# A change to a kernel

A Trainium2 kernel in raw Bass. Each change is traced through the code before it is run; then its result is given, and at the end why.

## The inputs

From the reference program:

~~~python
kernel_name = 'mk_xattn_seq_d2_seqx_r4_294ca2'
~~~

The reference program's inputs, by name, type and shape:

~~~text
x: float32 [16, 112, 320]
ctx_768: float32 [16, 375, 192]
L0_xattn_Wq: float32 [320, 320]
L0_xattn_Wk: float32 [192, 320]
L0_xattn_Wv: float32 [192, 320]
L0_xattn_Wq_ca: float32 [4, 320]
L0_xattn_Wk_ca: float32 [192, 320]
L0_xattn_Wv_ca: float32 [192, 320]
L0_xattn_Wout: float32 [320, 320]
L0_xattn_b_out: float32 [320]
L1_xattn_Wq: float32 [320, 320]
L1_xattn_Wk: float32 [192, 320]
L1_xattn_Wv: float32 [192, 320]
L1_xattn_Wo: float32 [320, 320]
L1_xattn_bo: float32 [320]
~~~

## The kernel

This version passes the check below. Parts that the changes do not touch are left out, as marked.

~~~python
from contextlib import ExitStack
import concourse.bass as bass
from concourse import mybir
F32 = mybir.dt.float32
F32R = mybir.dt.float32r
ALU = mybir.AluOpType
ACT = mybir.ActivationFunctionType
AX = mybir.AxisListType.X
B, SQ, HID = 16, 112, 320
SK, CAD, NTOK = 375, 192, 4
SKE = SK - NTOK
SKP = SK + 1
H0, D0 = 8, 40
H1, D1 = 20, 16
KC, NKC = 125, 3
P = 128
# ... lines 17 to 24 left out
C_WO0 = C_WO1 + 3 * HID
C_ALL = C_WO0 + 3 * HID
SLOTS, LAG, GROUP = 7, 2, 4
# ... lines 28 to 53 stand in the diff
        if i < SLOT_L1 and t < B:
            SCORED[t, i] = (0, t, i)
        elif i >= SLOT_L1 and t >= 1:
            SCORED[t, i] = (1, t - 1, i - SLOT_L1)
GROUPS = list(SCORED.values())
NUMBER = {g: n for n, g in enumerate(GROUPS)}
def filled(name, b):
    return AT[name, b] + 1
# ... lines 62 to 81 stand in the diff
        def sb(name, shape, dt=F32):
            return ctx.enter_context(nc.sbuf_tensor(name, shape, dt))
        def sem(name):
            return ctx.enter_context(nc.semaphore(name))
# ... lines 86 to 88 left out
        stage = sb("stage", [P, 4, NKC, SKP])
        PT = arena[:, 0:2688].rearrange("p (s k n) -> p s k n", s=2, k=NKC)
# ... lines 91 to 94 left out
        k0_stack = sb("k0_stack", [P, H0, SKP], F32R)
        k1_stack = [sb(f"k1_stack{i}", [P, H1 // 2, SKP], F32R) for i in range(2)]
        v0 = sb("v0", [P, NKC, H0 * 64])
        v1 = [sb(f"v1_{i}", [P, NKC, H1 * 32]) for i in range(2)]
        ctx_raw = sb("ctx_raw", [P, 2, SKP])
        ctx_hi = [sb(f"ctx_hi{i}", [P, 2, SKP], F32R) for i in range(2)]
        ctx_lo = [sb(f"ctx_lo{i}", [P, SKP], F32R) for i in range(2)]
        x_raw = sb("x_raw", [P, 3, SQ])
        x_hi = sb("x_hi", [P, 3, SQ], F32R)
# ... lines 104 to 110 stand in the diff
        o0T = sb("o0T", [P, 4, SQ])
        o1T = sb("o1T", [P, G1, SQ])
        hn0 = sb("hn0", [SQ, HID])
        hn1 = sb("hn1", [SQ, HID])
        x1 = sb("x1", [SQ, HID])
        x1b = [sb(f"x1b{i}", [SQ, HID]) for i in range(2)]
# ... lines 117 to 120 left out
        gst = sb("gst", [96, HID], F32R)
# ... lines 122 to 131 left out
        negmax = sb("negmax", [SQ, 2, GROUP])
# ... lines 133 to 140 left out
        p3T = sb("p3T", [96, SQ], F32R)
# ... lines 142 to 149 left out
        g_hi, g_lo = (v1[i][:, 0:2, :].rearrange("p k n -> p (k n)").rearrange("p (m n) -> p m n", m=4)
# ... lines 151 to 164 left out
        bankS = ctx.enter_context(nc.psum_tensor("bankS", [P, 2, 512], F32))
        bankST = ctx.enter_context(nc.psum_tensor("bankST", [P, NKC, 512], F32))
        bankO = ctx.enter_context(nc.psum_tensor("bankO", [P, 512], F32))
        bankX = [ctx.enter_context(nc.psum_tensor(f"bankX{i}", [P, 512], F32)) for i in range(2)]
        bank_mT = bankO[0:GROUP, 0:SQ]
        gq_banks = [bankST[:, 2, :], bankO[:, :], bankS[:, 0, :], bankS[:, 1, :]]
        g_banks = [bankST[:, 0, :], bankST[:, 1, :], bankST[:, 2, :], bankO[:, :]]
# ... lines 172 to 174 left out
        bd_loaded = sem("bd_loaded")
        bias_loaded = sem("bias_loaded")
        const_loaded = sem("const_loaded")
# ... lines 178 to 183 stand in the diff
        gq_done = sem("gq_done")
        gq_drained = sem("gq_drained")
        g_done = sem("g_done")
        g_rounded = sem("g_rounded")
        g_split = sem("g_split")
        g_stored = sem("g_stored")
        g_loaded = sem("g_loaded")
# ... lines 191 to 198 left out
        max_done = sem("max_done")
        mT_done = sem("mT_done")
        mT_copied = sem("mT_copied")
# ... lines 202 to 208 stand in the diff
        unit_filled = sem("unit_filled")
        bank_drained = [sem(f"bank_drained{i}") for i in range(2)]
        k1_rounded = sem("k1_rounded")
# ... lines 212 to 218 left out
        x_split = sem("x_split")
        ctx_split = sem("ctx_split")
# ... lines 221 to 233 left out
        out_stored = [sem(f"out_stored{i}") for i in range(2)]
# ... lines 235 to 247 left out
        def _(sp):
# ... lines 249 to 254 left out
            def load_x(b):
                if b > 0:
                    sp.wait_ge(x_split, b)
                    sp.wait_ge(ca_split, b)
                    sp.wait_ge(unit_filled, filled("W2", b - 1))
                sp.dma_start(x_raw[:, :, :].rearrange("p c q -> p (c q)").unsqueeze(1), xT_cols[:, b:b + 1, :])\
                    .then_inc(x_loaded, 16)
                sp.dma_start(ca_raw[:, :].unsqueeze(1), caS_cols[:, b:b + 1, :]).then_inc(ca_loaded, 16)
            def load_ctx(b):
                if b > 0:
                    sp.wait_ge(ctx_split, b)
                sp.dma_start(ctx_raw[:, :, :].rearrange("p c n -> p (c n)").unsqueeze(1), ctx_cols[:, b:b + 1, :])\
                    .then_inc(ctx_loaded, 16)
            def load_xp(b):
                if b > 0:
                    sp.wait_ge(xb_ready, b)
                    sp.wait_ge(unit_filled, filled("PV2", b - 1))
                sp.dma_start(xp[:, :].unsqueeze(1), xp_cols[:, b:b + 1, :]).then_inc(xp_loaded, 16)
            def stack_k0(b, rs):
                if b == 0:
                    sp.wait_ge(zeroed, 4)
                else:
                    sp.wait_ge(st_done, NUMBER[0, b - 1, 1] + 1)
                sp.wait_ge(bank_drained[bank("K0_2", b)], drained("K0_2", b))
                for r in rs:
                    nch = 3 if r < 2 else 2
                    for part, src in enumerate((k0_lo, k0_hi, k0_hi)):
                        to = D0 * part
                        sp.dma_start(k0_stack[to:to + D0, r:r + 3 * (nch - 1) + 1:3, :].bitcast(F32),
                                     src[D0 * r:D0 * r + D0, 0:nch, :]).then_inc(k0_stacked, 16)
            def stack_k1(b, rs):
                if b == 0:
                    sp.wait_ge(zeroed, 4)
                elif b >= 2:
                    sp.wait_ge(st_done, NUMBER[1, b - 2, G1 - 1] + 1)
                sp.wait_ge(bank_drained[bank("K1_2", b)], drained("K1_2", b))
                for r in rs:
                    for dst, src in k1_moves(b, r):
                        sp.dma_start(dst, src).then_inc(k1_stacked[b % 2], 16)
            sp.dma_start(cst[:, :], consts).then_inc(const_loaded, 16)
            sp.dma_start(bd[:, :, :], bd96).then_inc(bd_loaded, 16)
# ... lines 296 to 299 left out
            sp.dma_start(caT_sb[:, :, :], caT).then_inc(w_ca_loaded, 16)
            sp.dma_start(wca, w_ca).then_inc(w_ca_loaded, 16)
            load_xp(0)
            load_weights(4)
            load_weights(3)
            sp.wait_ge(w_split, 2)
            sp.dma_start(wqT_sb, wqT).then_inc(w_qT_loaded, 16)
            load_weights(2)
            sp.dma_start(bias_sb[:, :, :], bias).then_inc(bias_loaded, 16)
# ... lines 309 to 341 stand in the diff
        def _(pool):
            def rounded(hi, src):
                rows, cols = src.shape
                return nc.gpsimd.tensor_tensor(hi, src, one[0:rows, :].broadcast_to((rows, cols)), ALU.mult)
            def split_ca(b):
                pool.wait_ge(ca_loaded, 16 * (b + 1))
                if b > 0:
                    pool.wait_ge(unit_filled, filled("S2_1", b - 1))
                rounded(ca_st[:, :], ca_raw[:, :]).then_inc(pool_chain, 1)
                pool.wait_ge(pool_chain, 5 * b + 1)
                nc.gpsimd.tensor_tensor(ca_st[32:64, :], ca_raw[32:64, :], ca_st[32:64, :].bitcast(F32),
                                        ALU.subtract).then_inc(ca_split, 1)
            def split_x(b):
                pool.wait_ge(x_loaded, 16 * (b + 1))
                pool.wait_ge(ca_split, b + 1)
                if b > 0:
                    pool.wait_ge(unit_filled, filled("q0", b - 1))
                rounded(x_hi[:, :, :].rearrange("p c q -> p (c q)"),
                        x_raw[:, :, :].rearrange("p c q -> p (c q)")).then_inc(pool_chain, 1)
                pool.wait_ge(pool_chain, 5 * b + 2)
                nc.gpsimd.tensor_tensor(x_lo[:, :, :], x_raw[:, 0:2, :], x_hi[:, 0:2, :].bitcast(F32),
                                        ALU.subtract).then_inc(pool_chain, 1)
                pool.wait_ge(pool_chain, 5 * b + 3)
                nc.gpsimd.tensor_tensor(x_hi[64:128, 2, :], x_raw[64:128, 2, :],
                                        x_hi[64:128, 2, :].bitcast(F32), ALU.subtract).then_inc(x_split, 1)
# ... lines 367 to 388 left out
            def normalise2(b):
                pool.wait_ge(rsum2_done, b + 1)
                pool.wait_ge(w2_expanded if b == 0 else ctx_split, b + 1)
                nc.gpsimd.tensor_tensor(prob2[0:SQ], prob2[0:SQ],
                                        rsum2[:, :].unsqueeze(2).broadcast_to((SQ, H0, SQ)),
                                        ALU.mult).then_inc(prob2_ready, 1)
# ... lines 395 to 410 left out
            def stack_k1(b, rs):
                if b >= 2:
                    pool.wait_ge(st_done, NUMBER[1, b - 2, G1 - 1] + 1)
                pool.wait_ge(bank_drained[bank("K1_2", b)], drained("K1_2", b))
                for r in rs:
                    for dst, src in k1_moves(b, r):
                        pool.dma_start(dst, src).then_inc(k1_stacked_pool[b % 2], 16)
            nc.gpsimd.memset(qn[:, :].bitcast(F32), 0.0).then_inc(zeroed, 1)
            pool.wait_ge(const_loaded, 16)
            split_ca(0)
            split_x(0)
            split_ctx(0)
            expand_w2(0)
            for tile in (k0_stack, *k1_stack):
# ... lines 425 to 448 stand in the diff
                        nc.gpsimd.memset(v1[i][:, :, :].rearrange("p k (h d) -> p k h d", d=32)[:, :, :, D1:D1 + 1],
# ... lines 450 to 455 stand in the diff
                if t + 2 < B:
                    split_ca(t + 2)
                    split_x(t + 2)
        @block.scalar
        def _(act):
            def round_weights(i):
                act.wait_ge(w_loaded[i], 16)
                nc.scalar.activation(weight_part(i, WH), raw_weights[i], ACT.Copy).then_inc(w_rounded, 1)
# ... lines 464 to 469 left out
            def exps(g):
                layer, b, k = g
                n = NUMBER[g]
                dst = PT[:, n % 2]
                act.wait_ge(st_done, n + 1)
                if n >= 2:
                    act.wait_ge(pv_done, n - 1)
                if layer == 0:
                    nc.scalar.activation(dst[0:KC, 0:2, :], bankST[0:KC, 0:2, 0:GROUP * SQ], ACT.Exp)
                    nc.scalar.activation(dst[0:KC - NTOK, 2, :], bankST[0:KC - NTOK, 2, 0:GROUP * SQ], ACT.Exp)\
                        .then_inc(exp_done, 1)
                else:
                    nc.scalar.activation(dst[0:KC], bankST[0:KC, :, 0:GROUP * SQ], ACT.Exp).then_inc(exp_done, 1)
            def place_m(g):
                layer, b, k = g
                n = NUMBER[g]
                src = mT[:, n % MT_BUFS, :].bitcast(F32)
# ... lines 487 to 496 stand in the diff
                for h in range(4 * half, 4 * half + 4):
                    last = nc.scalar.activation(prob2[0:SQ, h, :], X[0:SQ, (h % 4) * SQ:(h % 4 + 1) * SQ], ACT.Exp,
                                                bias=negmax2[:, h:h + 1], accum_out=sum2[:, h:h + 1])
                last.then_inc(bank_drained[bank(f"S2_{half}", b)], 1)
            def unit(name, b):
                X = bankX[bank(name, b)]
                free = bank_drained[bank(name, b)]
# ... lines 504 to 510 left out
                if kind == "S3":
                    act.wait_ge(bank_drained[bank("S3", b)], drained("S3", b))
# ... lines 513 to 544 left out
                elif kind == "q0":
                    if b == 0:
                        act.wait_ge(zeroed, 1)
                    dst = qn[:, 0:H0 * 120].rearrange("p (h a d) -> p h a d", h=H0, a=3)[:, :, 0:3:2, :]
                    src = X[0:SQ, 0:HID].rearrange("p (h d) -> p h d", h=H0).unsqueeze(2)
                    nc.scalar.activation(dst, src.broadcast_to((SQ, H0, 2, D0)), ACT.Copy, scale=SCALE0)\
                        .then_inc(q0_rounded, 1)
                elif kind == "q1":
                    dst = qn[:, :].rearrange("p (h a d) -> p h a d", h=H1, a=4)[:, :, 0:3:2, :]
                    src = X[0:SQ, 0:HID].rearrange("p (h d) -> p h d", h=H1).unsqueeze(2)
                    nc.scalar.activation(dst, src.broadcast_to((SQ, H1, 2, D1)), ACT.Copy, scale=SCALE1)\
                        .then_inc(q1_rounded, 1)
                elif kind == "q0T":
                    if b >= 1:
                        act.wait_ge(st_done, NUMBER[0, b - 1, i] + 1)
                    nc.scalar.activation(q0T[0:M_ROW0, 4 * i:4 * i + 4, :].rearrange("p h q -> p (h q)"),
# ... lines 561 to 570 stand in the diff
                    nc.scalar.activation(w2s[:, :], X[0:96, 0:SQ], ACT.Copy, scale=SCALE0).then_inc(w2_rounded, 1)
                elif kind == "T2":
                    nc.scalar.activation(prob2T[0:SQ, 4 * i:4 * i + 4, :].rearrange("p h q -> p (h q)"),
                                         X[0:SQ, 0:4 * SQ], ACT.Copy).then_inc(free, 1)
                elif kind == "PV2":
                    nc.scalar.activation(hs1T.rearrange("p c q -> p (c q)"), X[:, 0:4 * SQ], ACT.Copy)\
                        .then_inc(free, 1)
                elif kind in ("hn0T", "hn1T", "x1T"):
                    nc.scalar.activation(act_hi[:, 0:2, :].rearrange("p c q -> p (c q)"), X[:, 0:2 * SQ], ACT.Copy)
                    nc.scalar.activation(act_hi[0:64, 2, :], X[0:64, 2 * SQ:3 * SQ], ACT.Copy)\
                        .then_inc(t_rounded, 1)
                elif kind == "p3T":
                    nc.scalar.activation(p3T[:, :], X[0:96, 0:SQ], ACT.Copy).then_inc(free, 1)
            def round_p3(b):
                act.wait_ge(p3_ready, b + 1)
                src = p3[:, :, :].rearrange("p h n -> p (h n)").unsqueeze(1)
                nc.scalar.activation(p3w[:, 0:3:2, :].bitcast(F32R), src.broadcast_to((SQ, 2, H0 * NTOK)), ACT.Copy)\
                    .then_inc(p3_rounded, 1)
# ... lines 589 to 591 left out
            unit("q0", 0)
            for i in range(3):
                unit(f"K0_{i}", 0)
            exps2(0, 0)
            exps2(0, 1)
            unit("q0T_0", 0)
            unit("q0T_1", 0)
            round_weights(2)
# ... lines 600 to 625 stand in the diff
                dve.wait_ge(w_rounded, {0: 1, 1: 2, 2: 3, 3: 4, 4: 5}[i])
                nc.vector.tensor_tensor(weight_part(i, WL), raw_weights[i], weight_part(i, WH).bitcast(F32),
                                        ALU.subtract).then_inc(w_split, 1)
            def drain_token_products():
                for n, dst in enumerate((k2bd, v2bd)):
                    dve.wait_ge(token_done, n + 1)
                    for c in range(3):
                        rows = P if c < 2 else 64
                        src = bankST[0:rows, n, c * 64:c * 64 + 64]
                        mask = mask3[0:rows, c, :]
                        if n == 0:
                            last = nc.vector.tensor_tensor(
# ... lines 638 to 640 left out
                        else:
                            last = nc.vector.tensor_tensor(
# ... lines 643 to 646 left out
                    last.then_inc(token_drained, 1)
            def drain_query_keys(m):
                dve.wait_ge(gq_done, m + 1)
                nc.vector.tensor_scalar(gq[:, m, :].rearrange("p (b h k) -> p h b k", b=B, h=H0),
                                        gq_banks[m].rearrange("p (h b k) -> p h b k", h=H0, b=B), SCALE0, None,
                                        ALU.mult).then_inc(gq_drained, 1)
            def split_g(m):
# ... lines 654 to 656 left out
                nc.vector.tensor_tensor(g_lo[:, m, :].bitcast(F32R), g_banks[m][:, 0:HID], g_hi[:, m, :],
                                        ALU.subtract).then_inc(g_split, 1)
            def scaled_lo(dst, src, scale, hi):
                return nc.vector.scalar_tensor_tensor(out=dst, in0=src, scalar=scale, in1=hi, op0=ALU.mult,
                                                      op1=ALU.subtract)
            def maximum(g, pair):
# ... lines 663 to 671 stand in the diff
                dve.wait_ge(mT_done, n + 1)
                nc.vector.tensor_copy(mT[:, n % MT_BUFS, :], bank_mT).then_inc(mT_copied, 1)
            def copy_o(g):
                layer, b, k = g
                n = NUMBER[g]
                dve.wait_ge(pv_done, n + 1)
                if layer == 0:
                    dst, src = o0T[:, 2 * k:2 * k + 2, :].rearrange("p c q -> p (c q)"), bankO[:, 0:2 * SQ]
                else:
                    at = (2 + n % 2) * SQ
                    dst, src = o1T[:, k, :], bankO[:, at:at + SQ]
                nc.vector.tensor_copy(dst, src).then_inc(o_copied, 1)
            def normalised(name, b, dst, X, heads, width, d, rec, ready):
                dve.wait_ge(unit_filled, filled(name, b))
                src = X[0:SQ, 0:heads * width].rearrange("p (h w) -> p h w", h=heads)
                nc.vector.reciprocal(rec.unsqueeze(2), src[:, :, d:d + 1]).then_inc(rec_done, 1)
# ... lines 688 to 691 left out
            def unit(name, b):
                X = bankX[bank(name, b)]
                free = bank_drained[bank(name, b)]
                kind, _, i = name.partition("_")
                i = int(i or 0)
                if kind == "K1":
                    dve.wait_ge(k1_rounded, 3 * b + i + 1)
                    rows = P if i < 2 else 64
                    nc.vector.tensor_tensor(k1_lo[0:rows, i, :].bitcast(F32R), X[0:rows, 0:SKP],
                                            k1_hi[0:rows, i, :], ALU.subtract).then_inc(free, 1)
                elif kind == "K0":
                    dve.wait_ge(k0_rounded, 3 * b + i + 1)
                    rows = 120 if i < 2 else 80
                    nc.vector.tensor_tensor(k0_lo[0:rows, i, :].bitcast(F32R), X[0:rows, 0:SKP],
                                            k0_hi[0:rows, i, :], ALU.subtract).then_inc(free, 1)
                elif kind == "q0":
                    dve.wait_ge(q0_rounded, b + 1)
                    parts = qn[:, 0:H0 * 120].rearrange("p (h a d) -> p h a d", h=H0, a=3)
                    scaled_lo(parts[:, :, 1, :], X[0:SQ, 0:HID].rearrange("p (h d) -> p h d", h=H0), SCALE0,
                              parts[:, :, 0, :].bitcast(F32)).then_inc(free, 1)
                elif kind == "q1":
                    dve.wait_ge(q1_rounded, b + 1)
# ... lines 714 to 719 stand in the diff
                elif kind == "S2":
                    dve.wait_ge(unit_filled, filled(name, b))
                    nc.vector.tensor_reduce(negmax2[:, 4 * i:4 * i + 4],
                                            X[0:SQ, 0:4 * SQ].rearrange("p (h k) -> p h k", h=4), axis=AX,
                                            op=ALU.max, negate=True).then_inc(max2_done, 1)
                elif kind == "S3":
                    dve.wait_ge(unit_filled, filled(name, b))
                    sc = X[0:SQ, 0:H0 * NTOK].rearrange("p (h k) -> p h k", h=H0)
                    nc.vector.tensor_reduce(negmax3[:, :], sc, axis=AX, op=ALU.max, negate=True)\
                        .then_inc(p3_vec, 1)
                    dve.wait_ge(p3_vec, 3 * b + 1)
                    nc.vector.tensor_tensor(p3[:, :, :], sc,
                                            negmax3[:, :].unsqueeze(2).broadcast_to((SQ, H0, NTOK)), ALU.add)\
                        .then_inc(free, 1)
# ... lines 734 to 757 left out
            def reciprocal2(b):
                dve.wait_ge(bank_drained[bank("S2_0", b)], drained("S2_0", b))
                dve.wait_ge(bank_drained[bank("S2_1", b)], drained("S2_1", b))
                nc.vector.reciprocal(rsum2[:, :], sum2[:, :]).then_inc(rsum2_done, 1)
            def normalise3(b):
                dve.wait_ge(exp3_done, b + 1)
                nc.vector.reduce_sum(sum3[:, :], p3[:, :, :], axis=AX).then_inc(p3_vec, 1)
                dve.wait_ge(p3_vec, 3 * b + 2)
                nc.vector.reciprocal(rsum3[:, :], sum3[:, :]).then_inc(p3_vec, 1)
                dve.wait_ge(p3_vec, 3 * b + 3)
                nc.vector.tensor_tensor(p3[:, :, :], p3[:, :, :],
                                        rsum3[:, :].unsqueeze(2).broadcast_to((SQ, H0, NTOK)), ALU.mult)\
                    .then_inc(p3_ready, 1)
            def split_p3(b):
                dve.wait_ge(p3_rounded, b + 1)
                nc.vector.tensor_tensor(p3w[:, 1, :].bitcast(F32R), p3[:, :, :].rearrange("p h n -> p (h n)"),
                                        p3w[:, 0, :], ALU.subtract).then_inc(p3_split, 1)
# ... lines 775 to 778 left out
            unit("q0", 0)
            for i in range(3):
                unit(f"K0_{i}", 0)
            unit("S2_0", 0)
            unit("S2_1", 0)
            drain_token_products()
            reciprocal2(0)
            for m in range(4):
                drain_query_keys(m)
# ... lines 788 to 818 stand in the diff
            def token_products():
                pe.wait_ge(w_ca_loaded, 32)
                for n in range(2):
                    for c in range(3):
                        m = P if c < 2 else 64
                        for a in range(2):
                            k = P if a == 0 else 64
                            last = nc.tensor.matmul(bankST[0:m, n, c * 64:c * 64 + 64],
                                                    wca[0:k, a, n * HID + c * P:n * HID + c * P + m],
                                                    caT_sb[0:k, a, :], start=(a == 0), stop=(a == 1))
                    last.then_inc(token_done, 1)
            spans = [(0, 0, 4, True, False), (1, 3, 4, False, True), (1, 4, 7, True, False), (2, 6, 7, False, True),
                     (2, 7, 8, True, True)]
            def query_keys(m):
# ... lines 833 to 835 left out
                for c, h0, h1, start, stop in spans:
                    k = P if c < 2 else 64
                    cols = slice(h0 * B * NTOK, h1 * B * NTOK)
                    last = nc.tensor.matmul(gq_banks[m][:, cols], wqT_sb[0:k, c, m * P:m * P + P], k2bd[0:k, c, cols],
                                            start=start, stop=stop)
                last.then_inc(gq_done, 1)
            def out_values(m):
# ... lines 843 to 847 left out
                for c in range(3):
                    k = P if c < 2 else 64
                    last = nc.tensor.matmul(g_banks[m][:, 0:HID], v2bd[0:k, c, m * P:m * P + P], wo0_raw[0:k, c, :],
                                            start=(c == 0), stop=(c == 2))
                last.then_inc(g_done, 1)
            def in_parts(dst, passes):
                for n, (lhs, rhs) in enumerate(passes):
                    last = nc.tensor.matmul(dst, lhs, rhs, start=(n == 0), stop=(n == len(passes) - 1))
                return last
            def unit(name, b):
                X = bankX[bank(name, b)]
# ... lines 859 to 865 stand in the diff
                        pe.wait_ge(ctx_split, b + 1)
                        if b == 0:
                            pe.wait_ge(w_split, 2)
# ... lines 869 to 871 left out
                    a, c = slice(at, at + m), slice(KV_COLS + at, KV_COLS + at + m)
                    last = in_parts(X[0:m, 0:SKP], [
                        (WH[:, a], hi[:, 0, :]), (WH[:, a], lo[:, :]), (WL[:, a], hi[:, 0, :]),
                        (WH[:, c], hi[:, 1, :]), (WL[:, c], hi[:, 1, :])])
                elif kind in ("V0", "V1"):
# ... lines 877 to 882 left out
                    last = in_parts(X[0:KC, 0:HID], [
# ... lines 884 to 963 left out
                elif kind == "T2":
                    if i == 0:
                        pe.wait_ge(prob2_ready, b + 1)
                    for h in range(4):
                        last = nc.tensor.transpose(X[0:SQ, h * SQ:h * SQ + SQ], prob2[0:SQ, 4 * i + h, :],
                                                   ident[0:SQ, 0:SQ])
                elif kind == "PV2":
# ... lines 971 to 973 left out
                    for h in range(H0):
                        last = nc.tensor.matmul(X[64 * (h % 2):64 * (h % 2) + 64, (h // 2) * SQ:(h // 2 + 1) * SQ],
                                                xp[:, 64 * h:64 * h + 64], prob2T[0:SQ, h, :],
                                                start=True, stop=True)
                elif kind == "S3":
# ... lines 979 to 981 left out
                    for c in range(4):
                        last = nc.tensor.matmul(X[0:SQ, 0:32], hs1T[:, c, :], gq[:, c, 32 * b:32 * b + 32],
                                                start=(c == 0), stop=(c == 3))
                last.then_inc(unit_filled, 1)
            def scores(g, pair):
                layer, b, k = g
                n = NUMBER[g]
                if n > 0 or pair > 0:
                    pe.wait_ge(max_done, 2 * n + pair)
                else:
                    pe.wait_ge(gq_drained, 4)
                if pair == 0 and layer == 0:
                    if k == 0:
                        pe.wait_ge(k0_stacked, 16 * DMAS_K0 * (b + 1))
                    pe.wait_ge(bank_drained[bank(f"q0T_{k}", b)], drained(f"q0T_{k}", b))
                if pair == 0 and layer == 1:
# ... lines 998 to 1000 left out
                    pe.wait_ge(bank_drained[bank(f"q1T_{k // 2}", b)], drained(f"q1T_{k // 2}", b))
                for j in range(2):
                    h = GROUP * k + 2 * pair + j
                    if layer == 0:
# ... lines 1005 to 1013 stand in the diff
                pe.wait_ge(max_done, 2 * n + 2)
                if n > 0:
                    pe.wait_ge(mT_copied, n)
                else:
                    pe.wait_ge(g_split, 4)
                if attended > 0:
                    pe.wait_ge(o_copied, attended)
                nc.tensor.transpose(bank_mT, negmax[:, n % 2, :], ident[0:SQ, 0:SQ]).then_inc(mT_done, 1)
            def shifted_scores(g):
                layer, b, k = g
                n = NUMBER[g]
                if layer == 0:
                    pe.wait_ge(m0_placed, 16 * (G0 * b + k + 1))
                else:
                    pe.wait_ge(m1_placed, 16 * (G1 * b + k + 1))
                if n > 0:
                    pe.wait_ge(exp_done, n)
                if layer == 0:
# ... lines 1032 to 1056 stand in the diff
                n = NUMBER[g]
                pe.wait_ge(exp_done, n + 1)
                pe.wait_ge(mT_copied, transposed)
                if n > 0:
                    pe.wait_ge(o_copied, n)
                if k == 0:
                    for i in range(NKC):
                        pe.wait_ge(bank_drained[bank(f"V{layer}_{i}", b)], drained(f"V{layer}_{i}", b))
                src = PT[:, n % 2]
# ... lines 1066 to 1069 left out
                for c, j in at_once:
                    h = GROUP * k + j
                    if layer == 0:
                        keys = KC if c < 2 else KC - NTOK
                        dst = bankO[64 * (j % 2):64 * (j % 2) + 64, (j // 2) * SQ:(j // 2 + 1) * SQ]
                        v = v0[0:keys, c, 64 * h:64 * h + 64]
                    else:
                        keys = KC
# ... lines 1078 to 1085 stand in the diff
                unit(name, 0)
            token_products()
            unit("q0T_0", 0)
            unit("q0T_1", 0)
            for m in range(4):
# ... lines 1091 to 1098 stand in the diff
                unit(f"V0_{i}", 0)
            attended = transposed = 0
            for t in ITERATIONS:
                for i in range(SLOTS):
# ... lines 1103 to 1121 stand in the diff
    import numpy as np
    import concourse.bacc as bacc
    from concourse.bass_utils import run_bass_kernel_spmd
    f = np.float32
    def rows3(w):
        return np.stack([w[..., 0:128, :], w[..., 128:256, :],
                         np.concatenate([w[..., 256:320, :]] * 2, axis=-2)], axis=-2)
# ... lines 1129 to 1147 left out
    first, rest = np.arange(128), np.tile(np.arange(128, 192), 2)
# ... lines 1149 to 1182 left out
~~~

## The check

Each version is built for the chip and then run in the instruction-level simulator with its race detector on. The run must end, and the outputs must be finite and agree with the reference within bounds. A version can fail by a data race, a semaphore race, a deadlock, NaN or inf, wrong values, a read of memory that it has not written, or a refusal by the build. The simulator fills memory that was never written with NaN and refuses most reads of bytes that still belong to an earlier tile.

## Change 1, to the kernel above

~~~diff
--- before.py
+++ after.py
@@ -28,26 +28,33 @@
 G0, G1 = H0 // GROUP, H1 // GROUP
 SLOT_L1 = 2
 M_ROW0, M_ROW1 = 3 * D0, 3 * D1
+ROWS1 = 64 + 3 * D1
 DMAS_K0, DMAS_K1 = 9, 12
 MT_BUFS = 4
 UNITS = [
-    ([("W2", 1), ("V1_0", -1)], [("q1T_0", -1), ("V1_1", -1), ("q1T_1", -1)]),
-    ([("V1_2", -1), ("q1T_2", -1), ("K1_0", 0)], [("N1a", -2), ("q0", 1), ("p3T", 0)]),
-    ([("K1_1", 0), ("N1b", -2), ("S2_0", 1)], [("hn1T", -2), ("K1_2", 0), ("S2_1", 1)]),
-    ([("K0_0", 1), ("q0T_0", 1)], [("K0_1", 1), ("out1", -2)]),
-    ([("N0", 0), ("K0_2", 1), ("q0T_1", 1)], [("hn0T", 0), ("T2_0", 1), ("V0_0", 1)]),
-    ([("T2_1", 1), ("out0", 0), ("V0_1", 1)], [("x1T", 0), ("PV2", 1)]),
-    ([("q1", 0), ("S3", 1)], [("V0_2", 1)]),
+    ([("V1_0", -1)], [("q1T_0", -1)], [("V1_1", -1)], [("W2", 1), ("PV2", 0)]),
+    ([("q1T_1", -1), ("V1_2", -1)], [("q1T_2", -1)], [("q0", 1)], [("N1a", -2), ("K1_0", 0)]),
+    ([("K1_1", 0)], [("S3", 0)], [("N1b", -2), ("S2_0", 1)], [("K1_2", 0)]),
+    ([("S2_1", 1)], [("K0_0", 1)], [("hn1T", -2), ("q0T_0", 1)], [("K0_1", 1)]),
+    ([("K0_2", 1)], [("N0", 0), ("p3T", 0)], [("out1", -2)], [("q0T_1", 1)]),
+    ([("hn0T", 0)], [("V0_0", 1)], [("out0", 0)], [("T2_0", 1)]),
+    ([("x1T", 0)], [("V0_1", 1), ("T2_1", 1)], [("q1", 0)], [("V0_2", 1)]),
 ]
-FIRST_UNITS = ["W2", "q0", "K0_0", "K0_1", "K0_2", "S2_0", "S2_1", "q0T_0", "q0T_1", "T2_0", "T2_1", "PV2", "S3",
+PHASES = range(4)
+DRAINS = {"q1T_0": 2, "q1T_1": 2, "q1T_2": 2}
+FIRST_UNITS = ["W2", "q0", "K0_0", "K0_1", "K0_2", "S2_0", "S2_1", "q0T_0", "q0T_1", "T2_0", "T2_1",
                "V0_0", "V0_1", "V0_2"]
 ITERATIONS = range(0, B + 2)
 def units_of(t, i, phase):
     return [(name, t + off) for name, off in UNITS[i][phase]
             if 0 <= t + off < B and not (off == 1 and t < 0)]
 ORDER = [(name, 0) for name in FIRST_UNITS] + [
-    u for t in ITERATIONS for i in range(SLOTS) for phase in (0, 1) for u in units_of(t, i, phase)]
+    u for t in ITERATIONS for i in range(SLOTS) for phase in PHASES for u in units_of(t, i, phase)]
 AT = {u: n for n, u in enumerate(ORDER)}
+DRAINED, _sums = {}, [0, 0]
+for n, (name, b) in enumerate(ORDER):
+    _sums[n % 2] += DRAINS.get(name, 1)
+    DRAINED[name, b] = _sums[n % 2]
 SCORED = {}
 for t in range(B + 1):
     for i in range(SLOTS):
@@ -62,20 +69,13 @@
 def bank(name, b):
     return AT[name, b] % 2
 def drained(name, b):
-    return AT[name, b] // 2 + 1
+    return DRAINED[name, b]
 def scored_at(t, i, before=0):
     n = SLOTS * t + i - before
     return SCORED.get((n // SLOTS, n % SLOTS))
 def heads_of(g):
     layer, _, k = g
     return range(GROUP * k, GROUP * k + GROUP)
-def m_column(layer, j):
-    return j if layer == 0 else 2 * (j % 2) + j // 2
-def st_place(layer, j, c):
-    if layer == 0:
-        return c, SQ * j
-    odd, pair = j % 2, j // 2
-    return (odd, SQ * (2 * c + pair)) if c < 2 else (2, SQ * (2 * odd + pair))
 def xattn_kernel(nc, xT, xpad, ctxT, caS, caT, w_all, w_ca, wqT, bd96, consts, bias, out):
     g_rows = nc.dram_tensor("g_rows", [B, 3, 32, HID], F32, kind="Internal").ap()
     with ExitStack() as ctx:
@@ -104,7 +104,8 @@
         x_lo = sb("x_lo", [P, 2, SQ], F32R)
         qn = sb("qn", [SQ, H1 * 64], F32R)
         q0T = sb("q0T", [P, H0, SQ], F32R)
-        q1T = [sb(f"q1T{i}", [P, H1 // 2, SQ], F32R) for i in range(2)]
+        q1T = sb("q1T", [P, H1 // 2, 2, SQ], F32R)
+        odd_rows = sb("odd_rows", [P, 1])
         xp = sb("xp", [SQ, H0 * 64])
         act_hi = sb("act_hi", [P, 3, SQ], F32R)
         act_lo = sb("act_lo", [P, 2, SQ], F32R)
@@ -178,6 +179,8 @@
         w_rounded = sem("w_rounded")
         w_split = sem("w_split")
         zeroed = sem("zeroed")
+        q1T_zeroed = sem("q1T_zeroed")
+        q1T_cleared = sem("q1T_cleared")
         v_cleared = sem("v_cleared")
         token_done = sem("token_done")
         token_drained = sem("token_drained")
@@ -202,7 +205,6 @@
         m0_placed = sem("m0_placed")
         m1_placed = sem("m1_placed")
         st_done = sem("st_done")
-        even_done = sem("even_done")
         exp_done = sem("exp_done")
         pv_done = sem("pv_done")
         o_copied = sem("o_copied")
@@ -309,33 +311,30 @@
             load_ctx(1)
             load_x(1)
             stack_k0(0, range(3))
+            for m in range(4):
+                sp.wait_ge(g_split, m + 1)
+                for part, src in enumerate((g_lo, g_hi, g_hi)):
+                    sp.dma_start(g_rows[4 * m:4 * m + 4, part], src[:, m, :]).then_inc(g_stored, 16)
             for t in ITERATIONS:
-                for i in range(SLOTS):
-                    if i == 0 and t + 1 < B:
-                        load_xp(t + 1)
-                    if i == 2 and t + 2 < B:
-                        load_x(t + 2)
-                        load_ctx(t + 2)
-                    if i == 3 and t < B:
-                        if t > 0:
-                            sp.wait_ge(unit_filled, filled("out0", t - 1))
-                        else:
-                            sp.wait_ge(g_stored, 16 * 12)
-                        sp.dma_start(gst[:, :].bitcast(F32), g_rows[t].rearrange("a r n -> (a r) n"))\
-                            .then_inc(g_loaded, 16)
-                    if i == 3 and t < B:
-                        stack_k1(t, (0, 1))
-                    if i == 4 and t < B:
-                        stack_k1(t, (2,))
-                    if i == 5 and t + 1 < B:
-                        stack_k0(t + 1, (0, 1))
-                    if i == 6 and t + 1 < B:
-                        stack_k0(t + 1, (2,))
-                    if i == 6 and t < B:
-                        stack_k1(t, (3,))
-                    if i == 4 and 0 <= t - 2:
-                        sp.wait_ge(bank_drained[bank("out1", t - 2)], drained("out1", t - 2))
-                        sp.dma_start(out[t - 2], x1b[t % 2][:, :]).then_inc(out_stored[t % 2], 16)
+                if t < B:
+                    if t > 0:
+                        sp.wait_ge(unit_filled, filled("out0", t - 1))
+                    else:
+                        sp.wait_ge(g_stored, 16 * 12)
+                    sp.dma_start(gst[:, :].bitcast(F32), g_rows[t].rearrange("a r n -> (a r) n"))\
+                        .then_inc(g_loaded, 16)
+                if t + 1 < B:
+                    load_xp(t + 1)
+                if t + 2 < B:
+                    load_x(t + 2)
+                    load_ctx(t + 2)
+                if t < B:
+                    stack_k1(t, range(4))
+                if t + 1 < B:
+                    stack_k0(t + 1, range(3))
+                if 0 <= t - 2:
+                    sp.wait_ge(bank_drained[bank("out1", t - 2)], drained("out1", t - 2))
+                    sp.dma_start(out[t - 2], x1b[t % 2][:, :]).then_inc(out_stored[t % 2], 16)
             for i in range(2):
                 sp.wait_ge(out_stored[i], 16 * (B // 2))
         @block.gpsimd
@@ -425,24 +424,26 @@
                 nc.gpsimd.memset(tile[:, :, :].bitcast(F32), 1.0).then_inc(zeroed, 1)
             normalise2(0)
             add_bias0(0)
+            split_ca(1)
+            split_x(1)
+            pool.wait_ge(x_split, 2)
+            nc.gpsimd.memset(odd_rows[:, :], 1.0).then_inc(q1T_zeroed, 1)
+            pool.wait_ge(q1T_zeroed, 1)
+            nc.gpsimd.memset(odd_rows[0:64, :], 0.0).then_inc(q1T_zeroed, 1)
+            pool.wait_ge(q1T_zeroed, 2)
+            nc.gpsimd.memset(q1T[:, :, :, :].bitcast(F32), 0.0).then_inc(q1T_cleared, 1)
             pool.wait_ge(g_done, 4)
             nc.gpsimd.memset(v0[:, :, :], 0.0).then_inc(v_cleared, 1)
             pool.wait_ge(v_cleared, 1)
             nc.gpsimd.memset(v0[:, :, :].rearrange("p k (h d) -> p k h d", d=64)[:, :, :, D0:D0 + 1], 1.0)\
                 .then_inc(zeroed, 1)
-            for m in range(4):
-                pool.wait_ge(g_split, m + 1)
-                for part, src in enumerate((g_lo, g_hi, g_hi)):
-                    pool.dma_start(g_rows[4 * m:4 * m + 4, part], src[:, m, :]).then_inc(g_stored, 16)
-            split_ca(1)
-            split_x(1)
             for t in ITERATIONS:
                 if t + 1 < B:
                     expand_w2(t + 1)
                     split_ctx(t + 1)
-                    normalise2(t + 1)
                 if t == 0:
                     pool.wait_ge(g_stored, 16 * 12)
+                    pool.wait_ge(ctx_split, 2)
                     for i in range(2):
                         nc.gpsimd.memset(v1[i][:, :, :], 0.0).then_inc(v_cleared, 1)
                         pool.wait_ge(v_cleared, 2 + i)
@@ -450,6 +451,9 @@
                                          1.0).then_inc(zeroed, 1)
                 if t < B:
                     stack_k1(t, range(4, 8))
+                if t + 1 < B:
+                    normalise2(t + 1)
+                if t < B:
                     add_bias1(t)
                 if t + 1 < B:
                     add_bias0(t + 1)
@@ -487,10 +491,10 @@
                 act.wait_ge(mT_copied, n + 1)
                 if layer == 0:
                     act.dma_start(q0T[M_ROW0:M_ROW0 + 1, GROUP * k:GROUP * k + GROUP, :].bitcast(F32),
-                                 src.unsqueeze(1)).then_inc(m0_placed, 16)
+                                  src.unsqueeze(1)).then_inc(m0_placed, 16)
                 else:
-                    act.dma_start(q1T[b % 2][M_ROW1:M_ROW1 + 65:64, 2 * k:2 * k + 2, :].bitcast(F32),
-                                 src).then_inc(m1_placed, 16)
+                    act.dma_start(q1T[M_ROW1:M_ROW1 + 1, 2 * k:2 * k + 2, :, :].bitcast(F32),
+                                  src.unsqueeze(1)).then_inc(m1_placed, 16)
             def exps2(b, half):
                 act.wait_ge(max2_done, 2 * b + half + 1)
                 X = bankX[bank(f"S2_{half}", b)]
@@ -561,10 +565,13 @@
                                          X[0:M_ROW0, 0:4 * SQ], ACT.Copy).then_inc(free, 1)
                 elif kind == "q1T":
                     g = 4 if i < 2 else 2
-                    if b >= 2:
-                        act.wait_ge(st_done, NUMBER[1, b - 2, G1 - 1] + 1)
-                    nc.scalar.activation(q1T[b % 2][:, 4 * i:4 * i + g, :].rearrange("p h q -> p (h q)"),
-                                         X[:, 0:g * SQ], ACT.Copy).then_inc(free, 1)
+                    if b == 0:
+                        act.wait_ge(q1T_cleared, 1)
+                    else:
+                        act.wait_ge(st_done, NUMBER[1, b - 1, min(2 * i + 1, G1 - 1)] + 1)
+                    nc.scalar.activation(q1T[0:64, 4 * i:4 * i + g, 0, :],
+                                         X[0:64, 0:g * SQ].rearrange("p (h q) -> p h q", h=g), ACT.Copy)\
+                        .then_inc(free, 1)
                 elif kind == "W2":
                     if b >= 1:
                         act.wait_ge(w2_expanded, b)
@@ -600,26 +607,27 @@
             unit("T2_0", 0)
             unit("T2_1", 0)
             round_weights(3)
-            unit("PV2", 0)
             round_weights(4)
-            unit("S3", 0)
             for m in range(4):
                 round_g(m)
             for i in range(3):
                 unit(f"V0_{i}", 0)
-            round_p3(0)
             for t in ITERATIONS:
                 for i in range(SLOTS):
-                    if scored_at(t, i, LAG):
-                        exps(scored_at(t, i, LAG))
-                    if scored_at(t, i, 1):
-                        place_m(scored_at(t, i, 1))
+                    late, before = scored_at(t, i, LAG), scored_at(t, i, 1)
                     for u in units_of(t, i, 0):
                         unit(*u)
+                    if late:
+                        exps(late)
                     for u in units_of(t, i, 1):
                         unit(*u)
-                    if i == SLOTS - 1 and t + 1 < B:
-                        round_p3(t + 1)
+                    if before:
+                        place_m(before)
+                    if i == 3 and t < B:
+                        round_p3(t)
+                    for phase in (2, 3):
+                        for u in units_of(t, i, phase):
+                            unit(*u)
         @block.vector
         def _(dve):
             def split_weights(i):
@@ -663,9 +671,8 @@
                 layer, b, k = g
                 n = NUMBER[g]
                 keys = SKE if layer == 0 else SK
-                first, step = (2 * pair, 1) if layer == 0 else (pair, 2)
                 dve.wait_ge(scores_done, 2 * n + pair + 1)
-                nc.vector.tensor_reduce(negmax[:, n % 2, first:first + step + 1:step], bankS[0:SQ, :, 0:keys], axis=AX,
+                nc.vector.tensor_reduce(negmax[:, n % 2, 2 * pair:2 * pair + 2], bankS[0:SQ, :, 0:keys], axis=AX,
                                         op=ALU.max, negate=True).then_inc(max_done, 1)
             def copy_mT(g):
                 n = NUMBER[g]
@@ -714,6 +721,16 @@
                     parts = qn[:, :].rearrange("p (h a d) -> p h a d", h=H1, a=4)
                     scaled_lo(parts[:, :, 1, :], X[0:SQ, 0:HID].rearrange("p (h d) -> p h d", h=H1), SCALE1,
                               parts[:, :, 0, :].bitcast(F32)).then_inc(free, 1)
+                elif kind == "q1T":
+                    g = 4 if i < 2 else 2
+                    dve.wait_ge(unit_filled, filled(name, b))
+                    if b == 0:
+                        dve.wait_ge(q1T_cleared, 1)
+                    else:
+                        dve.wait_ge(st_done, NUMBER[1, b - 1, min(2 * i + 1, G1 - 1)] + 1)
+                    nc.vector.tensor_scalar(q1T[:, 4 * i:4 * i + g, 1, :],
+                                            X[:, 0:g * SQ].rearrange("p (h q) -> p h q", h=g), odd_rows[:, :], None,
+                                            ALU.mult).then_inc(free, 1)
                 elif kind == "W2":
                     dve.wait_ge(w2_rounded, b + 1)
                     scaled_lo(w2s[64:96, :], X[64:96, 0:SQ], SCALE0, w2s[64:96, :].bitcast(F32)).then_inc(free, 1)
@@ -788,31 +805,33 @@
             split_weights(2)
             split_weights(3)
             split_weights(4)
-            unit("S3", 0)
             for m in range(4):
                 split_g(m)
-            normalise3(0)
-            split_p3(0)
             for t in ITERATIONS:
                 for i in range(SLOTS):
                     g, before, late = scored_at(t, i), scored_at(t, i, 1), scored_at(t, i, LAG)
                     if g:
                         maximum(g, 0)
+                    for u in units_of(t, i, 0):
+                        unit(*u)
                     if before:
                         copy_mT(before)
-                    for u in units_of(t, i, 0):
+                    if i == 4 and t + 1 < B:
+                        reciprocal2(t + 1)
+                    for u in units_of(t, i, 1):
                         unit(*u)
                     if g:
                         maximum(g, 1)
+                    for u in units_of(t, i, 2):
+                        unit(*u)
                     if late:
                         copy_o(late)
-                    if i == 3 and t + 1 < B:
-                        reciprocal2(t + 1)
-                    for u in units_of(t, i, 1):
+                    for u in units_of(t, i, 3):
                         unit(*u)
-                    if i == SLOTS - 1 and t + 1 < B:
-                        normalise3(t + 1)
-                        split_p3(t + 1)
+                    if i == 2 and t < B:
+                        normalise3(t)
+                    if i == 3 and t < B:
+                        split_p3(t)
         @block.tensor
         def _(pe):
             pe.wait_ge(const_loaded, 16)
@@ -859,7 +878,7 @@
                 kind, _, i = name.partition("_")
                 i = int(i or 0)
                 if AT[name, b] >= 2:
-                    pe.wait_ge(bank_drained[bank(name, b)], drained(name, b) - 1)
+                    pe.wait_ge(bank_drained[bank(name, b)], drained(name, b) - DRAINS.get(name, 1))
                 if kind in ("K0", "K1"):
                     hi, lo = ctx_hi[b % 2], ctx_lo[b % 2]
                     if kind == "K0" and i == 0:
@@ -1005,9 +1024,8 @@
                         last = nc.tensor.matmul(bankS[0:SQ, j, 0:SKE + 1], q0T[0:M_ROW0, h, :],
                                                 k0_stack[0:M_ROW0, h, 0:SKE + 1], start=True, stop=True)
                     else:
-                        row = slice(64 * (h % 2), 64 * (h % 2) + M_ROW1)
-                        last = nc.tensor.matmul(bankS[0:SQ, j, 0:SKP], q1T[b % 2][row, h // 2, :],
-                                                k1_stack[b % 2][row, h // 2, :], start=True, stop=True)
+                        last = nc.tensor.matmul(bankS[0:SQ, j, 0:SKP], q1T[0:ROWS1, h // 2, h % 2, :],
+                                                k1_stack[b % 2][0:ROWS1, h // 2, :], start=True, stop=True)
                 last.then_inc(scores_done, 1)
             def transpose_m(g, attended):
                 n = NUMBER[g]
@@ -1032,25 +1050,16 @@
                     for j, h in enumerate(heads_of(g)):
                         for c in range(NKC):
                             keys = KC if c < 2 else KC - NTOK
-                            n_bank, col = st_place(layer, j, c)
-                            last = nc.tensor.matmul(bankST[0:keys, n_bank, col:col + SQ],
+                            last = nc.tensor.matmul(bankST[0:keys, c, SQ * j:SQ * j + SQ],
                                                     k0_stack[0:M_ROW0 + 1, h, KC * c:KC * c + keys],
                                                     q0T[0:M_ROW0 + 1, h, :], start=True, stop=True)
                 else:
-                    for even_c, odd_c in ((2, 0), (0, 1), (1, 2)):
-                        for pair in range(2):
-                            for odd, c in ((0, even_c), (1, odd_c)):
-                                if odd == 1 and c == 2 and pair == 0:
-                                    pe.wait_ge(even_done, G1 * b + k + 1)
-                                j = 2 * pair + odd
-                                h = GROUP * k + j
-                                row = slice(64 * odd, 64 * odd + M_ROW1 + 1)
-                                n_bank, col = st_place(layer, j, c)
-                                last = nc.tensor.matmul(bankST[0:KC, n_bank, col:col + SQ],
-                                                        k1_stack[b % 2][row, h // 2, KC * c:KC * c + KC],
-                                                        q1T[b % 2][row, h // 2, :], start=True, stop=True)
-                                if odd == 0 and c == 2 and pair == 1:
-                                    last.then_inc(even_done, 1)
+                    for pair in range(2):
+                        for c in range(NKC):
+                            last = nc.tensor.matmul(
+                                bankST[0:KC, c, 2 * SQ * pair:2 * SQ * pair + 2 * SQ],
+                                k1_stack[b % 2][0:ROWS1, 2 * k + pair, KC * c:KC * c + KC],
+                                q1T[0:ROWS1, 2 * k + pair, :, :].rearrange("p a q -> p (a q)"), start=True, stop=True)
                 last.then_inc(st_done, 1)
             def attend(g, transposed):
                 layer, b, k = g
@@ -1078,8 +1087,7 @@
                         at = (2 + n % 2) * SQ
                         dst = bankO[32 * j:32 * j + 32, at:at + SQ]
                         v = v1[b % 2][0:keys, c, 32 * h:32 * h + 32]
-                    n_bank, col = st_place(layer, j, c)
-                    last = nc.tensor.matmul(dst, v, src[0:keys, n_bank, col:col + SQ], start=(c == 0),
+                    last = nc.tensor.matmul(dst, v, src[0:keys, c, SQ * j:SQ * j + SQ], start=(c == 0),
                                             stop=(c == NKC - 1))
                 last.then_inc(pv_done, 1)
             for name in FIRST_UNITS[:7]:
@@ -1091,8 +1099,6 @@
                 query_keys(m)
             unit("T2_0", 0)
             unit("T2_1", 0)
-            unit("PV2", 0)
-            unit("S3", 0)
             for m in range(4):
                 out_values(m)
             for i in range(3):
@@ -1103,19 +1109,23 @@
                     g, before, late = scored_at(t, i), scored_at(t, i, 1), scored_at(t, i, LAG)
                     if g:
                         scores(g, 0)
+                    for u in units_of(t, i, 0):
+                        unit(*u)
                     if late:
                         shifted_scores(late)
                     if before:
-                        transpose_m(before, NUMBER[late] if late else attended)
+                        transpose_m(before, attended)
                         transposed = NUMBER[before] + 1
-                    for u in units_of(t, i, 0):
+                    for u in units_of(t, i, 1):
                         unit(*u)
                     if g:
                         scores(g, 1)
+                    for u in units_of(t, i, 2):
+                        unit(*u)
                     if late:
                         attend(late, transposed)
                         attended = NUMBER[late] + 1
-                    for u in units_of(t, i, 1):
+                    for u in units_of(t, i, 3):
                         unit(*u)
 def kernel(x, ctx_768, L0_xattn_Wq, L0_xattn_Wk, L0_xattn_Wv, L0_xattn_Wq_ca, L0_xattn_Wk_ca, L0_xattn_Wv_ca,
            L0_xattn_Wout, L0_xattn_b_out, L1_xattn_Wq, L1_xattn_Wk, L1_xattn_Wv, L1_xattn_Wo, L1_xattn_bo):
~~~

### Trace

1. Hunks in order.
 - Constants: `ROWS1` = 112; `UNITS` in four phases; `DRAINS` gives each q1T unit two drains; `DRAINED` keeps running sums per bank. `m_column` and `st_place` go.
 - `q1T` becomes one [128,10,2,112] tile; `odd_rows` [128,1] is new. `q1T_zeroed` and `q1T_cleared` are added, `even_done` removed.
 - SP: takes the `g_rows` stores; its loop is flattened.
 - Pool: early `split_ca(1)`, `split_x(1)`, the new memsets, a later `normalise2`.
 - ACT: `place_m` writes row 48; the q1T drain writes half 0; units and `round_p3` move.
 - DVE: plain `negmax` columns; a new q1T drain for half 1; `normalise3`, `split_p3` and `reciprocal2` move.
 - PE: wait by `DRAINS`; scores and shifted scores over 112 rows; new phase order.

2. Space: old q1T took 2·10·112·4 = 8960 bytes per partition; the new tile takes 10·2·112·4 = 8960. `odd_rows` adds 4 bytes before alignment. Growth is negligible.

3. Do the counts match? `_sums[n % 2] += DRAINS.get(name, 1)` uses the same n as `bank`. PE waits for `drained(name, b) - DRAINS.get(name, 1)`, which is the sum before this unit. ACT and DVE each add one to `free` for q1T, giving two. PE refills that bank only after both, so a later unit's increment cannot stand in for a missing one. Prologue PE order is seven units, q0T, T2, V0, matching the shortened `FIRST_UNITS`.

4. Who initialises q1T and `odd_rows`? Pool writes `odd_rows` as 1, waits, sets rows 0:64 to 0, waits for `q1T_zeroed` 2, then clears q1T and increments `q1T_cleared`. Both drains at b=0 wait for `q1T_cleared` 1. Half 0 of rows 64:128 is never written again and stays zero. Each first read therefore has a writer.

5. Are the products right? Even heads: half 0 holds rows 0:64 and zeros in 64:112. Odd heads: `X * odd_rows` gives zeros in rows 0:64 and data below. `2*k+pair`, with moving columns (a q), gives head 4k+2·pair+a at column 112·(2·pair+a), matching `SQ*j` in `attend`. The m DMA fills [1,2,2,112] from four 112-element rows in order j; `negmax` is now in that order too.

6. Do pad rows 48:64 spoil the sum? q0 writes qn columns 0:960, overlapping the fourth part of many q1 heads, so half 0 may carry nonzero values there. The k1 stacks were filled with 1.0; `k1_moves` is left out, but three 16-row parts suggest those rows stay one. Each pad value then adds a constant over all keys of one query and head. Row 48 is present in the maximum and replaced by m later, so the exponent is off by one constant per query; the ones-column normalisation divides it out. This closes.

7. Are q1T overwrites ordered? q1T_0 of b waits for `st_done` of group 1 of b-1, q1T_1 for group 3, q1T_2 for group 4. At t, group 4 of b-1 is shifted in slot 1 before phase 1, where q1T_2 sits. ACT runs `exps(late)` first; DVE reaches phase 1 after phase 0. No cycle appears. `m1_placed` precedes `st_done`, so the old row-48 DMA has landed. `place_m` follows both maxima, hence both score reads.

8. Moved work. PV2(t) is slot 0 phase 3 and S3(t) slot 2 phase 1. `normalise3` ends slot 2, `round_p3` is ACT slot 3, `split_p3` ends DVE slot 3, p3T is slot 4. That chain moves forward. `load_xp(1)` waits for PV2(0), filled at t=0 slot 0. `load_x(t+2)` waits for W2(t+1), also slot 0. SP's `stack_k1`, `stack_k0` and out waits need slots 2, 4 and 4. Pool's `pool_chain` keeps b-order: 6, 7, 8 before split_ctx(1). `g_stored` comes from SP after `g_split`, before SP's loop. hs1T's storage is left out, so its longer life is not judged.

9. Is `attended` without `NUMBER[late]` weaker? `transpose_m` comes before `attend(late)`, so `attended` equals the previous group's number plus one, normally `NUMBER[late]`. `attend` waits `mT_copied`, `transposed`. bankO stays in turns.

10. Can two engines be in one PSUM bank? ACT's q1T drain reads `X[0:64, 0:g*SQ]`; DVE reads `X[:, 0:g*SQ]` of the same `bankX`. DVE waits for `unit_filled` and for `q1T_cleared` or `st_done`. ACT's visible waits are `q1T_cleared` or `st_done`; its generic unit lines are left out. Does DVE wait for ACT? No printed line does: `free` is only incremented by each. Take b=1, q1T_0: both are released by the fill and the same old `st_done`. Both then stream 448 columns from quadrants 0 and 1 of one bank. The Trainium skill's PSUM page counts ACT and DVE reads of one bank and quadrant together as a collision, reads against reads included, and says the hardware does not arbitrate.

11. Do other drains close this? K0, K1, q0, q1 and W2 have DVE wait for ACT's rounding semaphore; `exps2` waits for `max2_done`; ACT's S3 waits for the DVE drain. q1T_0, q1T_1 and q1T_2 have no such wait, in every batch. The overlap is left open.

12. Weighing: no byte is written while the other drain reads it, so the hazard rests on bank access alone, and whether the detector counts two reads is the main doubt. Arithmetic, counts and progress close. The forecast is a PSUM bank conflict between the two q1T drains, with a pass the main alternative.

Verdict before the run: it fails with a data race (chance of passing: 45 in 100).

### Result

The version failed with a data race.

~~~text
PsumBankConflict: PSUM bank conflict (core 0): DVE READ(bankX0) and the earlier Activation READ(bankX0) both use PSUM bank 6, partitions 0-31, and nothing orders them: the earlier instruction is Activation instruction #69 and engine DVE is only synchronized with Activation instructions through #67.
Prior Instruction I-1616 : ACT Activation wait:S[q1T_cleared]>=1 out=[dt.float32r@q1T_set:[[2240, 64], [224, 4], [1, 112]]] in=[dt.float32@bankX0_set:[[512, 64], [1, 448]], 0, 1, 0] func=ActivationFunctionType.Copy  update:S[bank_drained0]++1
Current Instruction I-3526 : DVE TensorScalarPtr wait:S[q1T_cleared]>=1 out=[dt.float32r@q1T_set+112:[[2240, 128], [224, 4], [1, 112]]] in=[dt.float32@bankX0_set:[[512, 128], [1, 448]], dt.float32@odd_rows_set:[[1, 128], [1, 1]]] op0=AluOpType.mult reverse0=False op1=AluOpType.bypass reverse1=False apply_transpose=False is_tensor_scalar_addr=False is_scalar_tensor_tensor=False is_tensor_tensor_scan=False negate_second_output=False  update:S[bank_drained0]++1
~~~

## Trying a fix

Step 10 found this: DVE's `I-3526` and ACT's `I-1616`, instruction #69, share bank 6 of `bankX0`, while DVE is synchronized only through #67. DVE must wait for ACT's increment, which brings `free` to `drained(name, b) - 1`. This one branch serves every q1T unit.

~~~diff
--- before.py
+++ after.py
@@ -729,4 +729,5 @@
                     else:
                         dve.wait_ge(st_done, NUMBER[1, b - 1, min(2 * i + 1, G1 - 1)] + 1)
+                    dve.wait_ge(free, drained(name, b) - 1)
                     nc.vector.tensor_scalar(q1T[:, 4 * i:4 * i + g, 1, :],
                                             X[:, 0:g * SQ].rearrange("p (h q) -> p h q", h=g), odd_rows[:, :], None,
~~~

PE fills the bank only after all earlier drains, so the count `drained(name, b) - 1` can come only from ACT's q1T drain; DVE's own increment follows its wait. ACT reaches that drain after `exps(late)`, whose scores PE issues before the q1T_0 and q1T_2 fills where both share a slot, so no cycle appears. Counts and space stay unchanged. The remaining risk is a second fault in moved work, such as the left-out storage of hs1T, hidden by this early stop. Chance of passing: 69 in 100.

The patched version passed the check.

The run confirms that the added wait orders DVE's q1T read after ACT's; it does not cover a chip, since the patched version was not run on one. The patch cures the fault and gives up the overlap of the two drains; DVE's later instructions wait behind the added wait too, since its queue is in order. The forecast's "ACT reaches that drain after `exps(late)`" is false for q1T_1: it sits in phase 0, which ACT runs before `exps(late)`.

## Why change 1 failed

The deciding rule is on the Trainium skill's PSUM page: ACT and DVE may not access one bank and quadrant together, reads against reads included. Before the change a single ACT copy drained each q1T unit, so no second reader needed ordering.

The page measures a hardware error and mostly wrong data for colliding readers, so a run on a chip would be harmed if the reads overlap. This kernel on a chip: not run.

The trace in hindsight. The forecast was right. Step 10 decided it: "Does DVE wait for ACT? No printed line does". Its example was batch 1, while the report is of batch 0; the code leaves both open, as step 10's wait on `q1T_cleared` or `st_done` covers.

The result settles step 12's doubt whether two reads count. Step 3's counts hold, and the repair rests on them: the sum before a q1T unit plus ACT's one is a count that DVE can wait for.

Step 10 noted that ACT's generic unit lines are left out, step 6 that `k1_moves` is, and step 8 left the longer life of hs1T unjudged. The patched version leaves the pad rows, the unit order and hs1T alone and passed, which supports steps 6 and 8 in the simulator only; the report's "nothing orders them" answers step 10.

To carry over. When two of TensorE, ACT and DVE access one PSUM bank in a shared 32-partition quadrant, two reads included, check that one access waits for the other's completion. For two drains of one unit, waiting for the same fill, and counting both drains before the refill, does not order their reads of the bank.
